# A change to a kernel

A Trainium2 kernel in raw Bass. Each change is traced through the code before it is run; then its result is given, and at the end why.

## The inputs

From the reference program:

~~~python
kernel_name = 'mk_gnn_preln_d4_gnn_r32_197a06'
~~~

The reference program's inputs, by name, type and shape:

~~~text
x: float32 [3125, 64]
src: int32 [103125]
dst: int32 [103125]
edge_attr_16: float32 [103125, 16]
edge_attr_8: float32 [103125, 8]
L0_gnn_Wl0: float32 [64, 64]
L0_gnn_Wr0: float32 [64, 64]
L0_gnn_b0: float32 [64]
L0_gnn_Wl1: float32 [64, 64]
L0_gnn_Wr1: float32 [64, 64]
L0_gnn_b1: float32 [64]
L0_gnn_Wl2: float32 [64, 64]
L0_gnn_Wr2: float32 [64, 64]
L0_gnn_b2: float32 [64]
L1_gnn_W_l: float32 [64, 64]
L1_gnn_b_l: float32 [64]
L1_gnn_W_r: float32 [64, 64]
L1_gnn_b_r: float32 [64]
L1_gnn_att: float32 [64]
L1_gnn_bias: float32 [64]
L1_gnn_gamma: float32 [64]
L1_gnn_beta: float32 [64]
L2_gnn_W: float32 [64, 64]
L2_gnn_b: float32 [64]
L3_gnn_W: float32 [64, 256]
L3_gnn_W_edge: float32 [16, 256]
L3_gnn_att_src: float32 [4, 64]
L3_gnn_att_dst: float32 [4, 64]
L3_gnn_att_edge: float32 [4, 64]
L3_gnn_bias: float32 [256]
L3_gnn_Wp: float32 [256, 64]
L3_gnn_bp: float32 [64]
L3_gnn_gamma: float32 [64]
L3_gnn_beta: float32 [64]
~~~

## The kernel

This version passes the check below. Parts that the changes do not touch are left out, as marked.

~~~python
from contextlib import ExitStack
import concourse.bass as bass
from concourse import mybir
ALU = mybir.AluOpType
ACT = mybir.ActivationFunctionType
F32 = mybir.dt.float32
BF16 = mybir.dt.bfloat16
FP16 = mybir.dt.float16
I32 = mybir.dt.int32
U32 = mybir.dt.uint32
AX_X = mybir.AxisListType.X
NODES = 3125
CH = 25
LO = NODES // CH
D = 64
HEADS = 4
EDGES = 103125
EP = 125
# ... lines 19 to 21 left out
U = 16
NI = 90
NT = U * NI
# ... lines 25 to 29 left out
    def __init__(self, eng, sem, start=0):
        self.eng, self.sem, self.n = eng, sem, start
# ... lines 32 to 46 left out
    def sb(self, name, shape, dt):
        return self.ctx.enter_context(self.nc.sbuf_tensor(f"{self.name}_{name}", shape, dt))
    def ps(self, name, shape, dt):
        return self.ctx.enter_context(self.nc.psum_tensor(f"{self.name}_{name}", shape, dt))
    def sem(self, name):
        self.sems.append(self.ctx.enter_context(self.nc.semaphore(f"{self.name}_{name}")))
        return self.sems[-1]
# ... lines 54 to 59 left out
            def _(pool):
                pool.iota(g.iota_free[:, :], [[1, P]], base=0, channel_multiplier=0,
                          allow_small_or_imprecise_dtypes=True).then_inc(ready, 1)
                pool.iota(g.iota_part[:, :], [[1, 1]], base=0, channel_multiplier=1,
                          allow_small_or_imprecise_dtypes=True).then_inc(ready, 1)
# ... lines 65 to 76 left out
def sort_edges(nc, g, src, dst, ea16, w_edge, att_edge):
    with Stage(nc, "sort") as st:
# ... lines 79 to 155 left out
            hot = s2.sem("hot")
            counted, copied = s2.sem("counted"), s2.sem("copied")
# ... lines 158 to 184 left out
                def _(act):
                    act.sem_inc(copied, 2)
                    with act.Fori(0, n_iter) as i:
                        for k in range(2):
                            act.wait_ge(counted, i * 2 + k + 3)
                            act.activation(pre[:, :, bass.ds(i * 2 * GT + k * GT + 1, GT)],
                                           cnt[k][:, 0:GT * CH].rearrange("p (t c) -> p c t", c=CH),
                                           ACT.Copy).then_inc(copied, 1)
# ... lines 193 to 197 left out
            rows = s2.ps("rows", [CH, 1], F32)
# ... lines 199 to 208 left out
            summed, end_out, end_in = s2.sem("summed"), s2.sem("end_out"), s2.sem("end_in")
# ... lines 210 to 213 left out
                def _(pool):
                    pool.iota(tile_no[:, :], [[1, U]], base=0, channel_multiplier=U,
                              allow_small_or_imprecise_dtypes=True).then_inc(numbered, 1)
                @block.tensor
                def _(pe):
                    pe.wait_ge(summed, 1)
                    pe.matmul(rows[:, :], g.after[0:CH, 0:CH], upto[:, CH - 1:CH], start=True, stop=True
                              ).then_inc(row_base, 1)
# ... lines 222 to 275 left out
        with Stage(nc, "place") as s2:
# ... lines 277 to 294 left out
                def _(pe):
                    for k in range(KB):
                        if k >= 2:
                            pe.wait_ge(b_ready, k - 1)
                        pe.transpose(ps_b[k % 2][0:NB, 0:EP], bucket[:, k::KB], g.ident[0:EP, 0:EP]
                                     ).then_inc(turned, 1)
                @block.scalar
                def _(act):
                    for k in range(KB):
                        act.wait_ge(turned, k + 1)
                        act.activation(b_t[:, k, :], ps_b[k % 2][0:NB, 0:EP], ACT.Copy).then_inc(b_ready, 1)
            hot = s2.sem("hot")
# ... lines 307 to 313 left out
            with nc.Block() as block:
# ... lines 315 to 349 left out
                def _(v):
# ... lines 351 to 378 left out
                    def fill(i, half, first, done):
# ... lines 380 to 390 left out
                        v.tensor_copy(stage[:, half, :, :], rec[:, bass.ds(i * KB + half * SB, SB), :]
                                      ).then_inc(staged, 1)
# ... lines 393 to 403 left out
                def _(pool):
                    rows = g.slots.rearrange("p n r -> (p n) r")
                    def scatter(n, half, count):
                        pool.wait_ge(staged, n * 2 + 2)
# ... lines 408 to 418 left out
def load_slots(nc, g, name, slots, attr=None):
# ... lines 420 to 424 left out
            def _(sp):
                sp.dma_start(recs[:, :, :], g.slots).then_inc(recs_in, 16)
            @block.vector
            def _(v):
                v.wait_ge(recs_in, 16)
                for n in range(2):
                    v.tensor_copy(slots[:, n, :], recs[:, :, n])
                if attr is not None:
                    v.tensor_copy(attr[:, :, :], recs[:, :, 2:REC])
def turn_slots(nc, g, name, slots, row_src, row_dst):
    with Stage(nc, name) as st:
        turned = [st.ps(f"turned{k}", [P, 1024], BF16) for k in range(2)]
        transposed, copied = st.sem("transposed"), st.sem("copied")
        with nc.Block() as block:
            @block.tensor
            def _(pe):
                for n in range(2):
                    for q in range(U // 4):
# ... lines 443 to 445 left out
                        for k in range(4):
                            mm = pe.transpose(turned[m % 2][0:NI, k * P:(k + 1) * P], slots[:, n, q * 4 + k:NT:U],
                                              g.ident_b[:, :])
                        mm.then_inc(transposed, 1)
            @block.scalar
            def _(act):
                for n, rows in enumerate((row_src, row_dst)):
                    for q in range(U // 4):
                        m = n * (U // 4) + q
                        act.wait_ge(transposed, m + 1)
                        act.activation(rows[:, q * 4:(q + 1) * 4, :].rearrange("i u e -> i (u e)"),
                                       turned[m % 2][0:NI, 0:4 * P], ACT.Copy).then_inc(copied, 1)
def chunks_of(nc, eng, where, i, n=U, most=CH - 1):
    _, values = nc.values_load_multi_w_load_instructions(
        where[0:1, bass.ds(i * n, n)], engines=[eng.engine], min_val=0, max_val=most,
        skip_runtime_bounds_check_because="the tile map is clamped to the last bucket on chip")
    return values
class ColumnHots:
    def __init__(self, g, st, n):
        self.g, self.n = g, n
        self.sq = st.sb("sq", [P, n, P], F32)
        self.squared, self.hot = st.sem("col_squared"), st.sem("col_hot")
    def squares(self, act, cols):
        for t in range(self.n):
            mm = act.activation(self.sq[:, t, :], self.g.iota_free[:, :], ACT.Square, bias=cols[:, t:t + 1], scale=-1.0)
        mm.then_inc(self.squared, 1)
    def hots(self, act, m, out):
        act.wait_ge(self.squared, m + 1)
        act.activation(out, self.sq[:, :, :], ACT.Relu, bias=1.0, scale=-1.0).then_inc(self.hot, 1)
def build_counts(nc, g, counts, slots):
    G = 4
    K = U // G
    with Stage(nc, "build") as st:
        where = st.sb("where", [1, NT], I32)
        dst_hots = ColumnHots(g, st, G)
        cols = [st.sb(f"cols{k}", [P, 2, G], F32) for k in range(K)]
# ... lines 482 to 484 left out
        zeroed, where_in, hot = st.sem("zeroed"), st.sem("where_in"), st.sem("hot")
        multiplied, added, staged = st.sem("multiplied"), st.sem("added"), st.sem("staged")
        with nc.Block() as block:
            @block.sync
            def _(sp):
# ... lines 490 to 497 stand in the diff
                        pool.tensor_copy(cols[k][:, :, :], slots[:, :, bass.ds(i * U + k * G, G)]
                                         ).then_inc(staged, 1)
            @block.scalar
            def _(act):
                act.sem_inc(dst_hots.hot, 1)
                with act.Fori(0, NI) as i:
                    for k in range(K):
                        n = i * K + k
                        act.wait_ge(staged, n + 1)
                        act.wait_ge(dst_hots.hot, n + 1)
                        dst_hots.squares(act, cols[k][:, 1, :])
                        dst_hots.hots(act, n, oh_d[k][:, :, :])
            @block.tensor
            def _(pe):
                pe.sem_inc(multiplied, K)
                with pe.Fori(0, NI) as i:
                    for k in range(K):
                        n = i * K + k
                        pe.wait_ge(hot, n * G + G)
                        pe.wait_ge(dst_hots.hot, n + 2)
                        pe.wait_ge(added, (n + 1) * G)
                        for t in range(G):
                            mm = pe.matmul(blk[k][:, t * LO:(t + 1) * LO], oh_s[k][:, t, 0:LO], oh_d[k][:, t, 0:LO],
                                           start=True, stop=True)
                        mm.then_inc(multiplied, 1)
# ... lines 523 to 528 stand in the diff
                    v.tensor_scalar(oh_s[k][:, t, :], g.iota_b[:, :], cols[k][:, 0, t:t + 1], None, ALU.is_equal
                                    ).then_inc(hot, 1)
                def step(i, cell, n, k, ahead):
                    if ahead:
                        v.wait_ge(staged, n + 2)
                    for t in range(G):
                        if ahead:
                            one_hot((k + 1) % K, t)
                        if t == 0:
                            v.wait_ge(multiplied, n + K + 1)
                        cells = counts[:, bass.ds(cell[k * G + t] * LO, LO)]
                        v.wait_ge(added, K * G + n * G + t)
                        v.tensor_tensor(cells, cells, blk[k][:, t * LO:(t + 1) * LO], ALU.add).then_inc(added, 1)
                v.wait_ge(staged, 1)
                for t in range(G):
                    one_hot(0, t)
# ... lines 545 to 551 left out
def split3(v, done, whole, parts, rest):
    done(v.tensor_copy(parts[:, :, 0, :], whole))
# ... lines 554 to 566 stand in the diff
                    pe.wait_ge(taken, cd + 1)
                    for cs in range(CH):
                        mm = pe.matmul(acc[cd % B][:, 0:N], counts[:, (cs * CH + cd) * LO:(cs * CH + cd + 1) * LO],
                                       parts[:, cs, 0:N], start=(cs == 0), stop=(cs == CH - 1))
                    mm.then_inc(summed, 1)
            @block.vector
            def _(v):
                v.sem_inc(taken, B)
                with v.Fori(0, CH // B) as i:
                    for k in range(B):
                        v.wait_ge(summed, i * B + k + 1)
                        if degree is not None:
                            v.tensor_copy(degree[:, bass.ds(i * B + k, 1)], acc[k][:, 3 * D:3 * D + 1])
# ... lines 580 to 582 left out
def linear(nc, g, name, rows, K, weights, M, bias, out):
    NW = len(weights)
    with Stage(nc, name) as st:
# ... lines 586 to 589 left out
        multiplied, added = st.sem("multiplied"), st.sem("added")
        with nc.Block() as block:
            @block.tensor
            def _(pe):
                for c in range(CH):
                    if c >= 2:
                        pe.wait_ge(copied, c - 1)
                    for w in range(NW):
                        mm = pe.transpose(turned[c % 2][:, w * P:w * P + LO], rows[:, c, w * K:(w + 1) * K],
                                          g.ident[0:LO, 0:LO])
                    mm.then_inc(transposed, 1)
                    if c >= 2:
                        pe.wait_ge(added, c - 1)
                    pe.wait_ge(copied, c + 1)
                    for w in range(NW):
                        mm = pe.matmul(prod[c % 2][:, 0:M], lhs[c % 2][:, w * P:w * P + LO], weights[w],
                                       start=(w == 0), stop=(w == NW - 1))
                    mm.then_inc(multiplied, 1)
            @block.scalar
            def _(act):
                for c in range(CH):
                    act.wait_ge(transposed, c + 1)
                    if c >= 2:
                        act.wait_ge(multiplied, c - 1)
                    act.activation(lhs[c % 2][:, :].rearrange("k (w p) -> k w p", w=NW)[:, :, 0:LO],
                                   turned[c % 2][:, 0:NW * P].rearrange("k (w p) -> k w p", w=NW)[:, :, 0:LO],
                                   ACT.Copy).then_inc(copied, 1)
            @block.vector
            def _(v):
                for c in range(CH):
                    v.wait_ge(multiplied, c + 1)
                    v.tensor_tensor(out[:, c, :], prod[c % 2][:, 0:M], bias, ALU.add).then_inc(added, 1)
# ... lines 622 to 646 left out
            def _(act):
                act.wait_ge(varied, 1)
                act.activation(var[:, :], var[:, :], ACT.Sqrt).then_inc(rooted, 1)
def layer_sage(nc, g, W, counts):
    with Stage(nc, "sage") as st:
        parts = st.sb("parts", [LO, CH, 3 * D + 4], BF16)
        rows = st.sb("rows", [LO, CH, 2 * D], F32)
# ... lines 654 to 659 left out
        for layer in range(3):
            chain = [st.sem(f"chain{layer}{k}") for k in range(3)]
            with nc.Block() as block:
                if layer == 0:
                    @block.sync
                    def _(sp):
                        for n in range(3):
                            sp.dma_start(w[0:D, n, :], W[f"L0_gnn_Wl{n}"]).then_inc(w_in, 16)
                            sp.dma_start(w[D:2 * D, n, :], W[f"L0_gnn_Wr{n}"]).then_inc(w_in, 16)
                            sp.dma_start(bias[:, n, :], W[f"L0_gnn_b{n}"].rearrange("(a f) -> a f", a=1)
                                         .to_broadcast([LO, D])).then_inc(w_in, 16)
                        sp.wait_ge(w_in, 16 * 9)
                @block.vector
                def _(v):
                    done = Chain(v, chain[0])
                    if layer == 0:
# ... lines 676 to 682 stand in the diff
                    done = Chain(v, chain[1])
                    if layer == 0:
                        done(v.tensor_scalar(inv[:, :], g.degree[:, :], 1.0, None, ALU.max))
                        done(v.reciprocal(inv[:, :], inv[:, :]))
                    done(v.tensor_tensor(rows[:, :, 0:D], rows[:, :, 0:D],
                                         inv[:, :].rearrange("p (c a) -> p c a", a=1).to_broadcast([LO, CH, D]),
                                         ALU.mult))
            linear(nc, g, f"sage_lin{layer}", rows, 2 * D, [w[:, layer, :]], D, bias[:, layer, :], rest)
            with nc.Block() as block:
                @block.vector
                def _(v):
                    done = Chain(v, chain[2])
                    if layer < 2:
# ... lines 696 to 713 stand in the diff
        h = st.sb("h", [LO, CH, D], F32)
        h0 = st.sb("h0", [LO, CH, D], F32)
# ... lines 716 to 723 left out
        with nc.Block() as block:
            @block.sync
            def _(sp):
                sp.dma_start(w[:, :], W["L2_gnn_W"]).then_inc(w_in, 16)
                sp.dma_start(bias[:, :], W["L2_gnn_b"].rearrange("(a f) -> a f", a=1).to_broadcast([LO, D])
                             ).then_inc(w_in, 16)
                sp.wait_ge(w_in, 32)
# ... lines 731 to 742 left out
            def _(act):
                act.wait_ge(lifted, 1)
                act.activation(n_src[:, :], n_src[:, :], ACT.Sqrt).then_inc(rooted, 1)
                act.activation(n_dst[:, :], n_dst[:, :], ACT.Sqrt).then_inc(rooted, 1)
        linear(nc, g, "prop_lin", h, D, [w[:, :]], D, bias[:, :], h0)
        B = 5
        STEPS = 10
        acc = [st.ps(f"acc{k}", [LO, 512], F32) for k in range(B)]
        split, summed, chain3, chain4 = st.sem("split"), st.sem("summed"), st.sem("chain3"), st.sem("chain4")
# ... lines 752 to 754 left out
        with nc.Block() as block:
            @block.tensor
            def _(pe):
                with pe.Fori(0, STEPS) as step:
                    pe.wait_ge(split, step + 1)
                    pe.sem_inc(started, 1)
                    for cd in range(CH):
                        pe.wait_ge(taken, step * CH + cd + 1)
                        for cs in range(CH):
                            mm = pe.matmul(acc[cd % B][:, 0:3 * D],
                                           counts[:, (cs * CH + cd) * LO:(cs * CH + cd + 1) * LO],
                                           parts[:, cs, :], start=(cs == 0), stop=(cs == CH - 1))
                        mm.then_inc(summed, 1)
            @block.vector
            def _(v):
# ... lines 770 to 773 left out
                with v.Fori(0, STEPS) as step:
# ... lines 775 to 778 left out
                    with v.Fori(0, CH // B) as i:
                        for k in range(B):
                            v.wait_ge(summed, step * CH + i * B + k + 1)
# ... lines 782 to 789 left out
GRP = 4
KG = U // GRP
NG = NT // GRP
def turn_scores(nc, g, name, H, scores, rows):
    with Stage(nc, name) as st:
# ... lines 795 to 799 left out
        with nc.Block() as block:
            @block.vector
            def _(v):
                done = Chain(v, chain_sem)
                flat = scores[:, :, :].rearrange("p n h -> p (n h)")
                done(v.tensor_copy(part[0][:, :], flat))
                done(v.tensor_tensor(part[1][:, :], flat, part[0][:, :], ALU.subtract))
                v.sem_inc(split, 1)
            @block.tensor
            def _(pe):
                pe.wait_ge(split, 1)
                m = 0
                for h in range(H):
                    for q in range(2):
                        src = part[q][:, :].rearrange("p (n h) -> p n h", h=H)
                        for u in range(0, U, 4):
                            if m >= 2:
                                pe.wait_ge(copied, m - 1)
                            for k in range(4):
                                mm = pe.transpose(turned[m % 2][0:NI, k * P:(k + 1) * P], src[:, u + k:NT:U, h],
                                                  g.ident_b[:, :])
                            mm.then_inc(transposed, 1)
                            m += 1
            @block.scalar
            def _(act):
                m = 0
                for h in range(H):
                    for q in range(2):
                        for u in range(0, U, 4):
                            act.wait_ge(transposed, m + 1)
                            act.activation(rows[:, u:u + 4, h, q, :],
                                           turned[m % 2][0:NI, 0:4 * P].rearrange("i (k e) -> i k e", k=4),
                                           ACT.Copy).then_inc(copied, 1)
# ... lines 833 to 836 left out
class Rows:
# ... lines 838 to 841 left out
        self.hot = [[st.sb(f"hot{s}_{k}", [LO, GRP * P], BF16) for k in range(HOT)] for s in range(len(sides))]
# ... lines 843 to 847 left out
        for ps, rows in zip(self.ps, self.sides):
# ... lines 849 to 851 left out
    def copy_group(self, act, m, b):
        n = len(self.sides)
        for s in range(n):
# ... lines 855 to 857 left out
            act.activation(self.wide[s][b][:, :], self.ps[s][0:LO, :], ACT.Copy).then_inc(self.copied, 1)
    def compare_side(self, v, g, m, s, b, k):
        v.wait_ge(self.copied, m * len(self.sides) + s + 1)
        v.tensor_scalar(self.hot[s][k][:, :], self.wide[s][b][:, :], g.iota_part[0:LO, 0:1], None, ALU.is_equal
                        ).then_inc(self.compared, 1)
def score_pass(nc, g, name, src_parts, dst_parts, W, finish, slots=None, attr=None, attr_sum=None):
    with Stage(nc, name) as st:
        where = st.sb("where", [1, 2 * NT], I32)
        dsts = st.sb("dsts", [1, NT + GRP], I32)
        rows = Rows(nc, st, (g.row_src, g.row_dst))
        ROOM = 256 if W > P else W
        ps_x = [st.ps(f"ps_x{k}", [P, max(512, GRP * ROOM)], F32) for k in range(2)]
        if attr is not None:
# ... lines 871 to 881 stand in the diff
            def _(sp):
                sp.dma_start(where[:, :], g.pairs_dram).then_inc(where_in, 16)
                sp.dma_start(dsts[:, GRP:], g.dst_dram).then_inc(where_in, 16)
            @block.tensor
            def _(pe):
                pe.sem_inc(gathered, 2)
                pe.wait_ge(where_in, 32)
# ... lines 889 to 895 stand in the diff
                                  attr[:, bass.ds(col + t, 1), :].rearrange("p a h -> p (a h)"),
                                  start=True, stop=True).then_inc(attr_mm, 1)
                for m in range(AHEAD + 1):
                    rows.spread_group(pe, g, m, 0, m)
                with pe.Fori(0, NI) as i:
                    chunk = chunks_of(nc, pe, where, i, 2 * U)
                    for k in range(KG):
                        n, b = i * KG + k, k % 2
                        pe.wait_ge(rows.compared, n * 2 + 2)
                        pe.wait_ge(used, n + 1)
                        for t in range(GRP):
                            cs, cd = chunk[k * 2 * GRP + 2 * t], chunk[k * 2 * GRP + 2 * t + 1]
                            parts = [(rows.hot[0][k], src_parts, cs), (rows.hot[1][k], dst_parts, cd)]
                            for m, (h, table, c) in enumerate(parts):
                                mm = pe.matmul(ps_x[b][:, t * ROOM:t * ROOM + W], h[:, t * P:(t + 1) * P],
                                               table[:, bass.ds(c, 1), 0:W].rearrange("p a f -> p (a f)"),
                                               start=(m == 0), stop=(m == 1))
                        mm.then_inc(gathered, 1)
                        rows.spread_group(pe, g, n + AHEAD + 1, i + (k + AHEAD + 1) // KG, (k + AHEAD + 1) % KG)
                        if attr is not None:
                            sum_attr(n, 1 - b, i * U + k * GRP)
                if attr is not None:
                    sum_attr(NG, (NG - 1) % 2, NT)
            if attr is not None:
                @block.gpsimd
                def _(pool):
                    with pool.Fori(0, NI) as i:
                        for k in range(KG):
                            pool.wait_ge(attr_mm, (i * KG + k) * GRP + GRP)
                            pool.tensor_copy(cols[k % 2][:, :], slots[:, 1, bass.ds(i * U + k * GRP, GRP)]
                                             ).then_inc(staged, 1)
            @block.scalar
            def _(act):
                for m in range(AHEAD + 1):
                    rows.copy_group(act, m, m % 2)
# ... lines 931 to 943 stand in the diff
                if attr is not None:
                    v.sem_inc(attr_added, 2 * GRP)
# ... lines 946 to 952 stand in the diff
                for m in range(AHEAD):
                    for s in range(2):
                        rows.compare_side(v, g, m, s, m % 2, m)
                with v.Fori(0, NI) as i:
                    if attr is not None:
                        chunk = chunks_of(nc, v, dsts, i)
                    for k in range(KG):
                        n, b = i * KG + k, k % 2
# ... lines 961 to 966 stand in the diff
                            v.wait_ge(attr_mm, n * GRP + 2 * GRP)
# ... lines 968 to 972 left out
                if attr is not None:
                    chunk = chunks_of(nc, v, dsts, NG, GRP)
                    v.wait_ge(attr_mm, NG * GRP + 2 * GRP)
                    v.wait_ge(attr_added, NG * GRP + 2 * GRP)
                    for t in range(GRP):
                        cell = attr_sum[:, t, bass.ds(chunk[t], 1), :].rearrange("p a h -> p (a h)")
                        attr_add(NG, (NG - 1) % 2, cell, t)
                    v.wait_ge(attr_added, NG * GRP + 3 * GRP)
# ... lines 981 to 984 left out
def max_pass(nc, g, name, H, rows, top):
    TB = GRP // H
    NQ = GRP // TB
    with Stage(nc, name) as st:
# ... lines 989 to 995 left out
        with nc.Block() as block:
            @block.sync
            def _(sp):
                sp.dma_start(where[:, GRP:], g.dst_dram).then_inc(where_in, 16)
            @block.tensor
            def _(pe):
# ... lines 1002 to 1004 left out
                with pe.Fori(0, NI) as i:
                    for k in range(KG):
                        n = i * KG + k
                        pe.wait_ge(dst_rows.compared, n + 1)
                        for q in range(NQ):
                            bank = ps_m[(k * NQ + q) % 4]
                            pe.wait_ge(reduced, n * NQ + q + 1)
                            if H == 1:
                                hot = dst_rows.hot[0][k][:, :]
                            else:
                                hot = dst_rows.hot[0][k][:, q * P:(q + 1) * P].rearrange("p (a e) -> p a e", a=1
# ... lines 1016 to 1023 left out
                            mm.then_inc(masked, 1)
                        dst_rows.spread_group(pe, g, n + AHEAD + 1, i + (k + AHEAD + 1) // KG, (k + AHEAD + 1) % KG)
            @block.scalar
            def _(act):
                for m in range(AHEAD + 1):
                    dst_rows.copy_group(act, m, m % 2)
                with act.Fori(0, NI) as i:
                    for k in range(KG):
                        dst_rows.copy_group(act, i * KG + k + AHEAD + 1, (k + 1) % 2)
            @block.vector
            def _(v):
# ... lines 1035 to 1063 left out
                chunk = chunks_of(nc, v, where, NG, GRP)
                v.wait_ge(reduced, NG * NQ + 4)
                v.wait_ge(raised, NG * GRP + GRP)
                for t in range(GRP):
                    raise_top(chunk[t], (NG - 1) % 2, t)
                v.wait_ge(raised, NG * GRP + 2 * GRP)
# ... lines 1070 to 1072 left out
def sum_pass(nc, g, name, H, scores, top_parts, src_parts, slots, total):
    M = H * D + H
    with Stage(nc, name) as st:
        where = st.sb("where", [1, 2 * NT], I32)
        dsts = st.sb("dsts", [1, NT + GRP], I32)
# ... lines 1078 to 1084 stand in the diff
        ps_y = [st.ps(f"ps_y{k}", [LO, 512], F32) for k in range(GRP)]
        where_in, cleared, gathered = (st.sem(n) for n in ("where_in", "cleared", "gathered"))
        staged, collected, lowered, weighed = (st.sem(n) for n in ("staged", "collected", "lowered", "weighed"))
        scaled, summed, added = (st.sem(n) for n in ("scaled", "summed", "added"))
        TOP = GRP * D
        with nc.Block() as block:
            @block.sync
            def _(sp):
                sp.dma_start(where[:, :], g.pairs_dram).then_inc(where_in, 16)
                sp.dma_start(dsts[:, GRP:], g.dst_dram).then_inc(where_in, 16)
# ... lines 1095 to 1101 stand in the diff
                        cs, cd = chunk[k * 2 * GRP + 2 * t], chunk[k * 2 * GRP + 2 * t + 1]
                        pe.matmul(ps_x[b][:, TOP + t * 3 * H:TOP + (t + 1) * 3 * H],
                                  rows.hot[1][k][:, t * P:(t + 1) * P],
                                  top_parts[:, bass.ds(cd, 1), :].rearrange("p a f -> p (a f)"), start=True, stop=True)
                        for q in range(3):
                            mm = pe.matmul(ps_x[b][:, t * D:(t + 1) * D], rows.hot[0][k][:, t * P:(t + 1) * P],
                                           src_parts[:, bass.ds(cs, 1), q * D:(q + 1) * D
                                                     ].rearrange("p a f -> p (a f)"),
                                           start=(q == 0), stop=(q == 2))
# ... lines 1111 to 1121 stand in the diff
                    chunk = chunks_of(nc, pe, where, i, 2 * U)
                    for k in range(KG):
                        n, b = i * KG + k, k % 2
                        pe.wait_ge(rows.compared, n * 2 + 2)
                        pe.wait_ge(scaled, n + 1)
                        gather(chunk, k, b)
                        sum_group(n, 1 - b)
                        rows.spread_group(pe, g, n + AHEAD + 1, i + (k + AHEAD + 1) // KG, (k + AHEAD + 1) % KG)
                sum_group(NG, (NG - 1) % 2)
            @block.gpsimd
# ... lines 1132 to 1138 stand in the diff
            def _(act):
                for m in range(AHEAD + 1):
                    rows.copy_group(act, m, m % 2)
# ... lines 1142 to 1154 stand in the diff
                v.memset(dsts[:, 0:GRP], 0).then_inc(cleared, 1)
                v.memset(oh[1][:, :, :], 0.0).then_inc(cleared, 1)
# ... lines 1157 to 1165 stand in the diff
                        ps_x[b][:, t * D:(t + w) * D].rearrange("p (t a f) -> p t a f", t=w, a=1
                                                                ).to_broadcast([P, w, H, D]),
# ... lines 1168 to 1174 stand in the diff
                for m in range(AHEAD):
                    for s in range(2):
                        rows.compare_side(v, g, m, s, m % 2, m)
                with v.Fori(0, NI) as i:
                    chunk = chunks_of(nc, v, dsts, i)
                    for k in range(KG):
                        n, b = i * KG + k, k % 2
                        before = chunk[k * GRP:(k + 1) * GRP]
# ... lines 1183 to 1186 left out
                        rows.compare_side(v, g, n + AHEAD, 0, b, (k + AHEAD) % HOT)
                        v.wait_ge(collected, n + 1)
# ... lines 1189 to 1204 stand in the diff
    with Stage(nc, "gat2") as st:
        slots = st.sb("slots", [P, 2, NT], BF16)
# ... lines 1207 to 1223 left out
        rows = st.sb("rows", [NI, U, 1, 2, P], BF16)
# ... lines 1225 to 1286 left out
            def _(v):
                done = Chain(v, chain[1])
                r = rest[:, :, 0]
                tp = top[:, :, 0]
                done(v.tensor_copy(top_parts[:, :, 0], tp))
                done(v.tensor_tensor(r, tp, top_parts[:, :, 0], ALU.subtract))
                done(v.tensor_copy(top_parts[:, :, 1], r))
                done(v.tensor_tensor(top_parts[:, :, 2], r, top_parts[:, :, 1], ALU.subtract))
        sum_pass(nc, g, "gat2_sum", 1, scores, top_parts, l_parts, slots, total)
        with Stage(nc, "gat2_end") as s2:
# ... lines 1297 to 1300 left out
            weighed, lowered, summed = s2.sem("weighed"), s2.sem("lowered"), s2.sem("summed")
# ... lines 1302 to 1307 left out
                def _(pe):
                    for n in range(2):
                        pe.wait_ge(parted, n + 1)
                        pe.matmul(ps[:, n * D:(n + 1) * D], ones[:, :], part[:, :], start=True, stop=True
                                  ).then_inc(summed, 1)
                @block.scalar
                def _(act):
                    act.wait_ge(lowered, 1)
                    act.activation(own[:, :, 0], own[:, :, 0], ACT.Exp).then_inc(weighed, 1)
                    act.wait_ge(lowered, 2)
                    act.activation(stat[:, 1, :], stat[:, 1, :], ACT.Sqrt).then_inc(rooted, 1)
# ... lines 1319 to 1348 left out
def layer_gat(nc, g, W):
    H = HEADS
# ... lines 1351 to 1431 left out
            attr = s2.sb("attr", [P, GRP + NT, H], F32)
# ... lines 1433 to 1439 left out
                def _(v):
                    done = Chain(v, chain[1])
                    v.memset(attr[:, 0:GRP, :], 0.0)
                    v.memset(attr_sum[:, :, :, :], 0.0)
                    split3(v, done, h[:, :, :], h_parts[:, :, :].rearrange("p c (s f) -> p c s f", s=3),
                           rest[:, :, :])
                    for k in range(2):
                        split3(v, done, a_sd[:, :, k * H:(k + 1) * H], a_parts[k], rest4[:, :, :])
# ... lines 1448 to 1483 left out
            rows = s2.sb("rows", [NI, U, H, 2, P], BF16)
# ... lines 1485 to 1489 left out
            def _(v):
                done = Chain(v, chain[3])
                v.memset(total[:, :, :], 0.0)
                split3(v, done, top[:, :, :], top_parts[:, :, :].rearrange("p c (s h) -> p c s h", s=3), rest4[:, :, :])
# ... lines 1494 to 1506 left out
                def _(act):
                    act.wait_ge(lowered, 1)
                    act.activation(own[:, :, :], own[:, :, :], ACT.Exp).then_inc(weighed, 1)
# ... lines 1510 to 1526 left out
                def _(act):
                    act.wait_ge(minned, 1)
                    act.activation(neg[:, :, :], neg[:, :, :], ACT.Exp).then_inc(exped, 1)
                    act.wait_ge(varied, 1)
                    act.activation(mean[:, :], mean[:, :], ACT.Sqrt).then_inc(rooted, 1)
# ... lines 1532 to 1560 left out
            def _(v):
                done = Chain(v, chain)
                done(v.tensor_scalar(low[:, :], slots[:, 0, :], 0.0, -BIG, ALU.is_lt, ALU.mult))
                for h in range(H):
                    done(v.tensor_tensor(scores[:, :, h], scores[:, :, h], low[:, :], ALU.add))
class Globals:
    pass
def program(nc, x, src, dst, ea16, w_edge, att_edge, out, **W):
    g = Globals()
    with Stage(nc, "g") as st:
        g.iota_free = st.sb("iota_free", [P, P], F32)
# ... lines 1572 to 1575 left out
        g.before = st.sb("before", [P, P], F32)
        g.after = st.sb("after", [P, P], F32)
# ... lines 1578 to 1581 left out
        g.slots = nc.dram_tensor("slots", (P, NT, REC), F32, kind="Internal").ap()
# ... lines 1583 to 1586 left out
        g.counts_dram = nc.dram_tensor("countsd", (LO, CH * NODES), BF16, kind="Internal").ap()
# ... lines 1588 to 1590 left out
        g.degree = st.sb("degree", [LO, CH], F32)
        g.degree_out = st.sb("degree_out", [LO, CH], F32)
        x_in, saved, loaded = st.sem("x_in"), st.sem("saved"), st.sem("loaded")
        with Stage(nc, "first") as s2:
            counts = s2.sb("counts", [LO, CH * NODES], BF16)
            with Stage(nc, "slots0") as s3:
                slots = s3.sb("slots", [P, 2, NT], BF16)
                load_slots(nc, g, "load0", slots)
                build_counts(nc, g, counts, slots)
            with nc.Block() as block:
                @block.sync
                def _(sp):
# ... lines 1603 to 1609 stand in the diff
                def _(sp):
                    sp.wait_ge(saved, 16)
        layer_gat2(nc, g, W)
        with Stage(nc, "second") as s2:
            counts = s2.sb("counts", [LO, CH * NODES], BF16)
            with nc.Block() as block:
                @block.sync
                def _(sp):
                    sp.dma_start(counts[:, :], g.counts_dram).then_inc(loaded, 16)
                    sp.wait_ge(loaded, 16)
            layer_appnp(nc, g, W, counts)
        layer_gat(nc, g, W)
        with nc.Block() as block:
            @block.sync
            def _(sp):
                sp.dma_start(out.rearrange("(p c) f -> p c f", p=LO), g.x[:, :, :]).then_inc(saved, 16)
                sp.wait_ge(saved, 32)
# ... lines 1627 to 1647 left out
~~~

## The check

Each version is built for the chip and then run in the instruction-level simulator with its race detector on. The run must end, and the outputs must be finite and agree with the reference within bounds. A version can fail by a data race, a semaphore race, a deadlock, NaN or inf, wrong values, a read of memory that it has not written, or a refusal by the build. The simulator fills memory that was never written with NaN and refuses most reads of bytes that still belong to an earlier tile. The race detector takes semaphore waits and drains, with what follows from them, as order. Queue order serves between TensorE's matmuls and transposes, except in the row-tile case below; on another engine it does not order a compute instruction's write after an earlier compute instruction's read, whatever the distance. It also counts as data races, when nothing orders them, two engines on one PSUM bank and 32-partition quadrant, reads included; two matmuls from different row tiles of one tiling mode into one bank and quadrant; and two Pool instructions in which different Q7 cores both read or both write the same 16 partitions, the cores being counted from each operand's start partition. A wait on an engine's compute instruction covers its earlier compute instructions. Most reads of SBUF or PSUM bytes last written under another tensor's name are refused, padding included.

## Change 1, to the kernel above

~~~diff
--- before.py
+++ after.py
@@ -490,8 +490,6 @@
                 sp.dma_start(where[:, :], g.cell_dram).then_inc(where_in, 16)
             @block.gpsimd
             def _(pool):
-                for n in range(5):
-                    pool.memset(counts[:, n * 5 * NODES:(n + 1) * 5 * NODES], 0.0).then_inc(zeroed, 1)
                 with pool.Fori(0, NI) as i:
                     for k in range(K):
                         pool.wait_ge(multiplied, i * K + k + 1)
@@ -523,6 +521,8 @@
             @block.vector
             def _(v):
                 v.sem_inc(added, K * G)
+                for n in range(5):
+                    v.memset(counts[:, n * 5 * NODES:(n + 1) * 5 * NODES], 0.0).then_inc(zeroed, 1)
                 v.wait_ge(zeroed, 5)
                 v.wait_ge(where_in, 16)
                 def one_hot(k, t):
@@ -554,13 +554,24 @@
     done(v.tensor_tensor(rest, whole, parts[:, :, 0, :], ALU.subtract))
     done(v.tensor_copy(parts[:, :, 1, :], rest))
     done(v.tensor_tensor(parts[:, :, 2, :], rest, parts[:, :, 1, :], ALU.subtract))
-def spmm(nc, g, name, counts, parts, out, degree=None):
+def spmm(nc, g, name, counts, parts, out, degree=None, degree_out=None):
     N = 3 * D + (1 if degree is not None else 0)
     B = 5
     with Stage(nc, name) as st:
         acc = [st.ps(f"acc{k}", [LO, 512], F32) for k in range(B)]
         summed, taken = st.sem("summed"), st.sem("taken")
-        with nc.Block() as block:
+        if degree_out is not None:
+            scrap = st.sb("scrap", [LO, 2, CH * LO], BF16)
+            counted = st.sem("counted")
+        with nc.Block() as block:
+            if degree_out is not None:
+                @block.scalar
+                def _(act):
+                    for cs in range(CH):
+                        if cs >= 2:
+                            act.wait_ge(counted, cs - 1)
+                        act.activation(scrap[:, cs % 2, :], counts[:, cs * CH * LO:(cs + 1) * CH * LO], ACT.Copy,
+                                       accum_out=degree_out[:, cs:cs + 1]).then_inc(counted, 1)
             @block.tensor
             def _(pe):
                 for cd in range(CH):
@@ -676,7 +687,8 @@
                         v.memset(parts[:, :, 3 * D:], 1.0)
                     split3(v, done, rows[:, :, D:2 * D], parts[:, :, 0:3 * D].rearrange("p c (s f) -> p c s f", s=3),
                            rest[:, :, :])
-            spmm(nc, g, f"sage_sum{layer}", counts, parts, rows[:, :, 0:D], g.degree if layer == 0 else None)
+            spmm(nc, g, f"sage_sum{layer}", counts, parts, rows[:, :, 0:D], g.degree if layer == 0 else None,
+                 g.degree_out if layer == 0 else None)
             with nc.Block() as block:
                 @block.vector
                 def _(v):
@@ -696,18 +708,6 @@
                         done(v.tensor_scalar(rows[:, :, D:2 * D], rest[:, :, :], 0.0, None, ALU.max))
                     else:
                         done(v.tensor_tensor(g.x[:, :, :], g.x[:, :, :], rest[:, :, :], ALU.add))
-def counts_rows(nc, g, counts, degree_out):
-    with Stage(nc, "degout") as st:
-        scrap = st.sb("scrap", [LO, 2, CH * LO], BF16)
-        s = st.sem("s")
-        with nc.Block() as block:
-            @block.scalar
-            def _(act):
-                for cs in range(CH):
-                    if cs >= 2:
-                        act.wait_ge(s, cs - 1)
-                    act.activation(scrap[:, cs % 2, :], counts[:, cs * CH * LO:(cs + 1) * CH * LO], ACT.Copy,
-                                   accum_out=degree_out[:, cs:cs + 1]).then_inc(s, 1)
 def layer_appnp(nc, g, W, counts):
     with Stage(nc, "prop") as st:
         parts = st.sb("parts", [LO, CH, 3 * D], BF16)
@@ -871,11 +871,10 @@
             oh = [st.sb(f"oh{k}", [P, GRP, P], F32) for k in range(2)]
             cols = [st.sb(f"cols{k}", [P, GRP], F32) for k in range(2)]
             A = attr.shape[2]
-            col_hots = ColumnHots(g, st, GRP)
             ps_a = [st.ps(f"ps_a{k}", [LO, 512], F32) for k in range(2)]
         where_in, cleared, attr_added = st.sem("where_in"), st.sem("cleared"), st.sem("attr_added")
         gathered, used = st.sem("gathered"), st.sem("used")
-        attr_mm, staged = st.sem("attr_mm"), st.sem("staged")
+        hot, attr_mm, staged = st.sem("hot"), st.sem("attr_mm"), st.sem("staged")
         steps = finish(st, ps_x, gathered, used)
         with nc.Block() as block:
             @block.sync
@@ -889,7 +888,7 @@
                 if attr is not None:
                     pe.sem_inc(attr_mm, GRP)
                 def sum_attr(n, b, col):
-                    pe.wait_ge(col_hots.hot, n + 1)
+                    pe.wait_ge(hot, n + 1)
                     pe.wait_ge(attr_added, n * GRP + GRP)
                     for t in range(GRP):
                         pe.matmul(ps_a[b][:, t * A:(t + 1) * A], oh[b][:, t, 0:LO],
@@ -931,13 +930,7 @@
                 with act.Fori(0, NI) as i:
                     for k in range(KG):
                         n, b = i * KG + k, k % 2
-                        if attr is not None:
-                            act.wait_ge(staged, n + 1)
-                            act.wait_ge(col_hots.hot, n + 1)
-                            col_hots.squares(act, cols[b])
                         rows.copy_group(act, n + AHEAD + 1, 1 - b)
-                        if attr is not None:
-                            col_hots.hots(act, n, oh[b][:, :, :])
             @block.vector
             def _(v):
                 v.sem_inc(used, 2)
@@ -946,7 +939,7 @@
                     v.memset(oh[1][:, :, :], 0.0).then_inc(cleared, 1)
                     v.memset(dsts[:, 0:GRP], 0).then_inc(cleared, 1)
                     v.wait_ge(cleared, 2)
-                    v.sem_inc(col_hots.hot, 1)
+                    v.sem_inc(hot, 1)
                 v.wait_ge(where_in, 32)
                 def attr_add(n, b, cell, t):
                     v.tensor_tensor(cell, cell, ps_a[b][:, t * A:(t + 1) * A], ALU.add).then_inc(attr_added, 1)
@@ -961,6 +954,12 @@
                         steps[0](v, i, n, k, b)
                         v.wait_ge(gathered, n + 1)
                         rows.compare_side(v, g, n + AHEAD, 0, b, (k + AHEAD) % HOT)
+                        if attr is not None:
+                            v.wait_ge(staged, n + 1)
+                            for t in range(GRP):
+                                mm = v.tensor_scalar(oh[b][:, t, :], g.iota_free[:, :],
+                                                     cols[b][:, t:t + 1], None, ALU.is_equal)
+                            mm.then_inc(hot, 1)
                         steps[1](v, i, n, k, b)
                         rows.compare_side(v, g, n + AHEAD, 1, b, (k + AHEAD) % HOT)
                         if attr is not None:
@@ -1078,7 +1077,7 @@
         rows = Rows(nc, st, (g.row_src, g.row_dst))
         oh = [st.sb(f"oh{k}", [P, GRP, P], F32) for k in range(2)]
         cols = [st.sb(f"cols{k}", [P, GRP], F32) for k in range(2)]
-        col_hots = ColumnHots(g, st, GRP)
+        col_hots = ColumnHots(g, st, GRP) if H > 1 else None
         below = [st.sb(f"below{k}", [P, GRP, H], F32) for k in range(2)]
         y = [st.sb(f"y{k}", [P, GRP, M], F32) for k in range(2)]
         ps_x = [st.ps(f"ps_x{k}", [P, 512], F32) for k in range(2)]
@@ -1095,7 +1094,7 @@
             @block.tensor
             def _(pe):
                 pe.sem_inc(gathered, 2)
-                pe.sem_inc(summed, GRP)
+                pe.sem_inc(summed, 1)
                 pe.wait_ge(where_in, 32)
                 def gather(chunk, k, b):
                     for t in range(GRP):
@@ -1111,11 +1110,12 @@
                     mm.then_inc(gathered, 1)
                 def sum_group(n, b):
                     pe.wait_ge(scaled, n + 2)
-                    pe.wait_ge(col_hots.hot, n + 1)
+                    pe.wait_ge(added, n * GRP + GRP)
+                    if col_hots is not None:
+                        pe.wait_ge(col_hots.hot, n + 1)
                     for t in range(GRP):
-                        pe.wait_ge(added, n * GRP + t + 1)
-                        pe.matmul(ps_y[t][:, 0:M], oh[b][:, t, 0:LO], y[b][:, t, :], start=True, stop=True
-                                  ).then_inc(summed, 1)
+                        mm = pe.matmul(ps_y[t][:, 0:M], oh[b][:, t, 0:LO], y[b][:, t, :], start=True, stop=True)
+                    mm.then_inc(summed, 1)
                 for m in range(AHEAD + 1):
                     rows.spread_group(pe, g, m, 0, m)
                 with pe.Fori(0, NI) as i:
@@ -1132,7 +1132,7 @@
             def _(pool):
                 with pool.Fori(0, NI) as i:
                     for k in range(KG):
-                        pool.wait_ge(summed, (i * KG + k) * GRP + GRP)
+                        pool.wait_ge(summed, i * KG + k + 1)
                         pool.tensor_copy(cols[k % 2][:, :], slots[:, 1, bass.ds(i * U + k * GRP, GRP)]
                                          ).then_inc(staged, 1)
             @block.scalar
@@ -1142,13 +1142,15 @@
                 with act.Fori(0, NI) as i:
                     for k in range(KG):
                         n, b = i * KG + k, k % 2
-                        act.wait_ge(staged, n + 1)
-                        act.wait_ge(col_hots.hot, n + 1)
-                        col_hots.squares(act, cols[b])
+                        if col_hots is not None:
+                            act.wait_ge(staged, n + 1)
+                            act.wait_ge(col_hots.hot, n + 1)
+                            col_hots.squares(act, cols[b])
                         act.wait_ge(lowered, n + 1)
-                        act.wait_ge(summed, n * GRP + GRP)
+                        act.wait_ge(summed, n + 1)
                         act.activation(y[b][:, :, H * D:M], below[b][:, :, :], ACT.Exp).then_inc(weighed, 1)
-                        col_hots.hots(act, n, oh[b][:, :, :])
+                        if col_hots is not None:
+                            col_hots.hots(act, n, oh[b][:, :, :])
                         rows.copy_group(act, n + AHEAD + 1, 1 - b)
             @block.vector
             def _(v):
@@ -1157,9 +1159,12 @@
                 v.memset(y[1][:, :, :], 0.0).then_inc(cleared, 1)
                 v.wait_ge(cleared, 3)
                 v.sem_inc(scaled, 2)
-                v.sem_inc(col_hots.hot, 1)
+                if col_hots is not None:
+                    v.sem_inc(col_hots.hot, 1)
                 v.sem_inc(added, GRP)
                 v.wait_ge(where_in, 32)
+                def one_hot(b, t):
+                    v.tensor_scalar(oh[b][:, t, :], g.iota_free[:, :], cols[b][:, t:t + 1], None, ALU.is_equal)
                 def scale(b, t, w):
                     return v.tensor_tensor(
                         y[b][:, t:t + w, 0:H * D].rearrange("p t (h f) -> p t h f", h=H),
@@ -1168,7 +1173,6 @@
                         y[b][:, t:t + w, H * D:M].rearrange("p t (h a) -> p t h a", a=1).to_broadcast([P, w, H, D]),
                         ALU.mult)
                 def add(chunk, n, t):
-                    v.wait_ge(summed, (n + 1) * GRP + t + 1)
                     v.wait_ge(added, (n + 1) * GRP + t)
                     cell = total[:, bass.ds(chunk, 1), :].rearrange("p a f -> p (a f)")
                     v.tensor_tensor(cell, cell, ps_y[t][:, 0:M], ALU.add).then_inc(added, 1)
@@ -1189,16 +1193,23 @@
                         v.tensor_tensor(below[b][:, :, :], scores[:, bass.ds(i * U + k * GRP, GRP), :],
                                         below[b][:, :, :], ALU.subtract).then_inc(lowered, 1)
                         rows.compare_side(v, g, n + AHEAD, 1, b, (k + AHEAD) % HOT)
-                        add(before[0], n, 0)
+                        if col_hots is None:
+                            v.wait_ge(staged, n + 1)
+                            for t in range(GRP):
+                                one_hot(b, t)
                         v.wait_ge(weighed, n + 1)
-                        scale(b, 0, 1)
-                        add(before[1], n, 1)
-                        scale(b, 1, 1)
-                        add(before[2], n, 2)
-                        scale(b, 2, 1)
-                        add(before[3], n, 3)
-                        scale(b, 3, 1).then_inc(scaled, 1)
+                        if H > 1:
+                            scale(b, 0, 1)
+                        v.wait_ge(summed, n + 2)
+                        for t in range(GRP):
+                            add(before[t], n, t)
+                            if H == 1 and t % 2 == 0:
+                                mm = scale(b, t, 2)
+                            elif H > 1 and t < GRP - 1:
+                                mm = scale(b, t + 1, 1)
+                        mm.then_inc(scaled, 1)
                 last = chunks_of(nc, v, dsts, NG, GRP)
+                v.wait_ge(summed, NG + 2)
                 for t in range(GRP):
                     add(last[t], NG, t)
 def layer_gat2(nc, g, W):
@@ -1603,7 +1614,6 @@
                     sp.dma_start(g.x[:, :, :], x.rearrange("(p c) f -> p c f", p=LO)).then_inc(x_in, 16)
                     sp.wait_ge(x_in, 16)
                     sp.dma_start(g.counts_dram, counts[:, :]).then_inc(saved, 16)
-            counts_rows(nc, g, counts, g.degree_out)
             layer_sage(nc, g, W, counts)
             with nc.Block() as block:
                 @block.sync
~~~

### Trace

1. Hunks in order.
   - `build_counts`: five `counts` memsets move from Pool to Vector; semaphore `zeroed`.
   - `spmm`: new argument `degree_out`, SBUF `scrap` [LO, 2, CH*LO] BF16, semaphore `counted`, a scalar block.
   - `layer_sage`: passes `g.degree_out` at layer 0; `counts_rows` and its call go.
   - `score_pass`: `ColumnHots` goes; semaphore `hot`; `oh[b]` is written by Vector with `is_equal`.
   - `sum_pass`: `col_hots` only if H > 1; `summed` counts groups (start 1); one-hots on Vector for H = 1; the `scale`/`add` order changes.

2. Memsets. Five spans of 5*3125 = 15625 columns cover 78125 = CH*NODES. Each start is a multiple of 31250 bytes, legal for a 2-byte type. Vector issues them, then `v.wait_ge(zeroed, 5)`, before any `tensor_tensor(cells, ...)`. Only Vector touches `counts` in this block's printed lines. Pool loses no wait: its loop opens with `pool.wait_ge(multiplied, ...)`, and PE gives K at the start.

3. `spmm` scalar block. Does ACT overwrite `scrap` too early? At cs = 2 it waits `counted` >= 1, so activation 0 is complete; at cs = 24 it waits 23, so activation 22 is. Each `accum_out` column is distinct. ACT and PE both only read `counts`, as does the DMA storing it, so no write meets a read. ACT touches no PSUM here, so the `acc` banks stay with PE and Vector. `degree_out` was filled in a block of its own before; it is now filled in a block ending before the sage division, and its consumer is in the later `prop` stage. `scrap` is written before anything else and never read.

4. Space. `scrap` is 2*3125*2 = 12500 bytes per partition, now live together with the sage buffers. In bytes: `counts` 156250, `parts` 25*196*2 = 9800, `rows` 25*128*4 = 12800, `rest` as F32 25*64*4 = 6400, `w` and `bias` 768 each, `inv` 100, `scrap` 12500. That is 199386. Globals that can be estimated: `iota_free`, `before`, `after`, `ident` 2048; `iota_b`, `ident_b` 512; `iota_part` 4; `g.x` 6400; two degrees 200; 9164 in all. The sum is about 208550, against about 208 KiB usable by the Trainium skill's page "SBUF — State Buffer": about 4,300 bytes remain. The declarations of `rest`, `inv` and some globals are left out, so this is not exact.

   Could `row_src` and `row_dst` (4096 bytes each if BF16) be global? In the passing code `load_slots` under `counts` needs `recs` of 1440*REC*4; REC is 6, since `recs[:, :, 2:REC]` fills four heads. That is 34560 + 5760 + 156250 = 196570. With 9164 and 8192 more it would be 213926, over the limit. So on these estimates they are not live there, and the sage total fits on what is printed.

5. `score_pass`, first trips. `hot` starts at 1, after `v.wait_ge(cleared, 2)`. PE's `sum_attr(0, 1)` needs `hot` 1 and reads the zeroed `oh[1]`; `attr_mm` goes 4 to 8. Pool at n = 0 needs `attr_mm` 4 and stages `cols[0]`; Vector needs `staged` 1, writes `oh[0]`, and `hot` becomes 2. `sum_attr(1, 0)` needs 2, which is right.

   Middle, n = 10: Vector writes `oh[0]` after `staged` 11, which needs `attr_mm` 44. That is `sum_attr(9, 0)` done, the last reader of `oh[0]`. Pool's overwrite of `cols[0]` needs the same 44; `sum_attr(9)` waited `hot` 10, hence one-hot group 8, the last reader of `cols[0]`. Last: `sum_attr(NG)` needs `hot` NG+1 = 1 + NG increments. Counts agree.

6. Can the new `v.wait_ge(staged, n + 1)` close a cycle? It needs PE's `sum_attr(n-1)`, which needs `hot` n (Vector trip n-2) and `attr_added` n*4; starting from 8, trips up to n-3 suffice. Just before it, `compare_side` for group n+AHEAD already waits `copied`, whose source is the spread of PE trip n-1, directly ahead of that `sum_attr`. Nothing there needs Vector trip n, so no cycle appears in the printed lines. Spread's own waits are left out and unchanged.

7. `sum_pass`, counts. `summed` starts at 1; after `sum_group(n)` it is n+2. Pool at n waits n+1, i.e. `sum_group(n-1)`, the last reader of `oh[b]` and `y[b]`. ACT's exp waits the same. Vector's `v.wait_ge(summed, n + 2)` is exactly `sum_group(n)`, whose results the adds take. After the loop NG+2 = 1 + (NG+1) calls. Correct.

8. Is `ps_y` shared unsafely? `sum_group(n)` starts after `added` n*4+4, i.e. all 4n earlier adds. Vector reads banks only after the whole group's last matmul. So PE and Vector never share a `ps_y` bank, even though `scaled` is now attached to a scale ahead of `add` 3: the `added` wait covers that add separately.

9. H = 1 one-hots. Vector writes `oh[b]` after `staged` n+1, hence after `sum_group(n-1)`. PE reads it in `sum_group(n+1)`, which waits `scaled` n+3; this is group n's last scale, issued after the one-hots, and a wait on it covers them. `cols[b]` is overwritten only after `summed` n+1; `sum_group(n-1)` waited `scaled` n+1, i.e. trip n-2, whose one-hots read it. `oh[1]`'s memset is closed by `v.wait_ge(cleared, 3)`.

10. H > 1. `scale(b, 0, 1)` now precedes the `summed` wait. It writes `y[b]` after `weighed` n+1, whose exp waited `summed` n+1, so the old reader is done. Scales 1, 2 and 3 follow adds 0, 1 and 2; `mm` is scale 3. `cols[b]` for ACT is protected through `col_hots.hot` in `sum_group`. `ps_x[b]` is rewritten by `gather(n+2)` after `scaled` n+3, group n's last scale.

11. Cycle in `sum_pass`? Vector trip n waits `sum_group(n)`, which needs scales and adds through trip n-1 and, for H > 1, `hots` n-1. PE reaches it after `gather(n)`, needing `scaled` n+1. Everything required is from earlier trips.

12. Shapes and values. For H = 1, `scale(b, t, 2)` views 128 PSUM columns as [P, 2, 1, 64], matching `y` and the broadcast weight; t = 0 and 2 cover four edges. Only one tensor input is in PSUM. `is_equal` over F32 `iota_free` with an F32 [P, 1] pointer gives the same 0/1 as relu(1 - d²) on integers; a -1 slot gives 0 both ways.

13. Weighing. No race, count mismatch or cycle was found. The riskiest new access is Vector's write of `oh[b]` against PE's earlier read, closed by `v.wait_ge(staged, n + 1)` through Pool's `summed` or `attr_mm` wait. The remaining doubt is `scrap`'s space, with about 4.3 KB estimated spare and some declarations unseen. The forecast is a pass.

Verdict before the run: it passes the check (chance of passing: 84 in 100).

### Result

The version passed the check.

## Why change 1 passed

A near version failed with a data race:

~~~text
PsumBankConflict: PSUM bank conflict (core 0): PE WRITE(gat2_sum_ps_y3) and the earlier DVE READ(gat2_sum_ps_y3) both use PSUM bank 7, partitions 0-31, and nothing orders them: the earlier instruction is DVE instruction #9993 and engine PE is only synchronized with DVE instructions through #9992.
Prior Instruction I-8091 : DVE TensorTensor out=[dt.float32@gat2_total_set:R[DVE_tmp_8096][[1625, 125], [1, 65]]] in=[dt.float32@gat2_total_set:R[DVE_tmp_8096][[1625, 125], [1, 65]], dt.float32@gat2_sum_ps_y3_set:[[512, 125], [1, 65]]] op=AluOpType.add  update:S[gat2_sum_added]++1
[cut]
~~~

From that version to this one:

~~~diff
--- before.py
+++ after.py
@@ -1111,4 +1111,5 @@
                 def sum_group(n, b):
                     pe.wait_ge(scaled, n + 2)
+                    pe.wait_ge(added, n * GRP + GRP)
                     if col_hots is not None:
                         pe.wait_ge(col_hots.hot, n + 1)
~~~

The weakest place is the reuse of `ps_y[3]` in `sum_pass`. The change puts the `scaled` increment on the last `scale`, which Vector issues before the trip's last `add(before[t], n, t)`. For H = 1 the order ends `add` 2, `scale(b, 2, 2)`, `add` 3. So `pe.wait_ge(scaled, n + 2)` says nothing about `add` 3 reading `ps_y[3]`.

`pe.wait_ge(added, n * GRP + GRP)` closes this. `added` starts at 4 and gains 4 per trip, so 4n + 4 is reached only after `add` 3 of trip n-1.

The near version lacks just that line. Its message names the pair: a PE write and a DVE read of `gat2_sum_ps_y3`, bank 7, with PE synchronized through DVE #9992 and the read being #9993. #9992 is likely the scale carrying `scaled`.

The rule is in the message and in the Trainium skill's PSUM page: TensorE and VectorE must not use one bank and quadrant at once; the page says the chip does not arbitrate.

In the kernel before the change, `pe.wait_ge(added, n * GRP + t + 1)` guarded each bank, and `scale(b, 3, 1).then_inc(scaled, 1)` came after `add` 3.

The trace in hindsight. The forecast was right. Step 8 decided it: it counted the `added` wait as "all 4n earlier adds" and saw that `scaled` now sits ahead of `add` 3, which is the exact gap the near version opens. Step 4 rested on declarations left out (among them `rest`, `inv`, globals, and REC inferred as 6); its listed terms add up to 208550 bytes, and the pass settles that the space suffices in this build. Step 6 left the spread's own waits unseen; the pass shows no cycle was met. Step 13 named `oh[b]` as the riskiest access instead of `ps_y[3]`, though step 8 had closed the latter.

To carry over. When per-item waits are merged into one and a completion increment moves to an earlier instruction of the same engine, list the instructions issued after that increment and find the separate wait that covers each one's PSUM read before the bank is rewritten.
